# A change to a kernel

A Trainium2 kernel in raw Bass. Each change is traced through the code before it is run; then its result is given, and at the end why.

## The inputs

From the reference program:

~~~python
kernel_name = 'mk_decoder_preln_d2_seqx_r4_7da46f'
~~~

The reference program's inputs, by name, type and shape:

~~~text
x: float32 [2, 1024, 256]
ctx_1024: float32 [2, 154, 256]
mask_BxSxS2_bk1: bool [2, 1024, 154]
L0_attn_Wq: float32 [256, 512]
L0_attn_Wk: float32 [256, 1024]
L0_attn_Wv: float32 [256, 512]
L0_attn_Wb: float32 [256, 8]
L0_attn_Wa: float32 [256, 4]
L0_attn_Wg: float32 [256, 256]
L0_attn_Wo: float32 [256, 256]
L0_attn_A_log: float32 [4]
L0_attn_dt_bias: float32 [4]
L0_attn_wq_conv: float32 [512, 4]
L0_attn_wk_conv: float32 [1024, 4]
L0_attn_wv_conv: float32 [512, 4]
L0_attn_o_norm_weight: float32 [64]
L0_xattn_Wq: float32 [1024, 256]
L0_xattn_bq: float32 [1024]
L0_xattn_Wkv: float32 [2048, 256]
L0_xattn_bkv: float32 [2048]
L0_xattn_Wo: float32 [256, 1024]
L0_xattn_bo: float32 [256]
L0_ffn_Wg: float32 [256, 8]
L0_ffn_W1: float32 [8, 256, 1024]
L0_ffn_b1: float32 [8, 1024]
L0_ffn_W2: float32 [8, 1024, 256]
L0_ffn_b2: float32 [8, 256]
L1_attn_Wqkv: float32 [768, 256]
L1_attn_Wproj: float32 [256, 256]
L1_attn_bproj: float32 [256]
L1_xattn_Wq: float32 [256, 256]
L1_xattn_bq: float32 [256]
L1_xattn_Wk: float32 [256, 256]
L1_xattn_bk: float32 [256]
L1_xattn_Wv: float32 [256, 256]
L1_xattn_bv: float32 [256]
L1_xattn_Wo: float32 [256, 256]
L1_xattn_bo: float32 [256]
L1_ffn_gate_w: float32 [32, 256]
L1_ffn_gate_bias: float32 [32]
L1_ffn_expert_gate: float32 [32, 128, 256]
L1_ffn_expert_up: float32 [32, 128, 256]
L1_ffn_expert_down: float32 [32, 256, 128]
L1_ffn_shared_gate: float32 [256, 256]
L1_ffn_shared_up: float32 [256, 256]
L1_ffn_shared_down: float32 [256, 256]
~~~

## The kernel

This version passes the check below. Parts that the changes do not touch are left out, as marked.

~~~python
from contextlib import ExitStack
import numpy as np
import concourse.bass as bass
from concourse import mybir
F32 = mybir.dt.float32
F32R = mybir.dt.float32r
BF16 = mybir.dt.bfloat16
I32 = mybir.dt.int32
U8 = mybir.dt.uint8
ALU = mybir.AluOpType
ACT = mybir.ActivationFunctionType
AX = mybir.AxisListType.X
P = 128
B, T, D = 2, 1024, 256
NT = B * T // P
TB = T // P
KD = D // P
S2 = 154
HALF = S2 // 2
# ... lines 20 to 22 left out
R = P // B
CT = R // NH
NC = T // CT
NB = 8
BT_ = T // NB
CB = BT_ // CT
NCH = (H * DK + NH * H * DK + NH * H * DV) // P
LEVELS = [1, 2, 4, 8, 16, 32]
XH, XD = 16, 64
NE0, FF, CAP = 8, 1024, 512
DIGIT = 3
AH, AD, WIN = 16, 16, 128
NE1, TOPK, NG, TOPG, FI, RSCALE = 32, 8, 4, 2, 128, 2.5
NSH = 2
# ... lines 37 to 64 left out
    at, n = {}, 0
    for k, a in c.items():
        at[k] = (n, a.shape[1])
# ... lines 68 to 79 left out
class Count:
    def __init__(self, sem):
        self.sem, self.n, self.at = sem, 0, {}
    def mark(self, *step):
        self.n += 1
        self.at[step] = self.n
class Bank:
    def __init__(self, ap, filled, emptied):
        self.ap, self.filled, self.emptied, self.n, self.at = ap, filled, emptied, 0, {}
    def turn(self, *step):
        self.n += 1
        self.at[step] = self.n
class Engine:
    def __init__(self, e, own):
        self.e, self.own, self.n, self.known = e, own, 0, {}
    def wait_ge(self, sem, value):
        if value > self.known.get(id(sem), 0):
            self.e.wait_ge(sem, value)
            self.known[id(sem)] = value
# ... lines 99 to 105 left out
def program(nc, a, out, stages="ABCDEF"):
    _, at, _, _ = constant_arrays()
    with ExitStack() as ctx:
        def sem(name):
            return ctx.enter_context(nc.semaphore(name))
        def sb(name, shape, dt=F32, ctx=ctx):
            return ctx.enter_context(nc.sbuf_tensor(name, shape, dt))
# ... lines 113 to 115 left out
        X = sb("X", [P, NT, D])
# ... lines 117 to 124 left out
        wa = sb("wa", [P, 8192])
        XT = sb("XT", [P, KD, B * T])
        ctxT, b_bk, c_wg = sb("ctxT", [P, KD, B * S2]), sb("b_bk", [P, XH * XD // P]), sb("c_wg", [P, KD, 32])
        around_c = ctx.enter_context(ExitStack())
        wb = sb("wb", [P, 8192], ctx=around_c)
# ... lines 130 to 135 left out
        x_back = [sem(f"x_back{i}") for i in range(NT // 2)]
        x_in = [sem(f"x_in{i}") for i in range(4)]
        x_done = {}
# ... lines 139 to 145 stand in the diff
                tiles = slice(i * NT // 4, (i + 1) * NT // 4)
                y.e.dma_start(X[:, tiles, :], a["x"].rearrange("b (t p) d -> p (b t) d", p=P)[:, tiles, :]).then_inc(x_in[i], 16)
            load_x(0)
# ... lines 149 to 154 left out
        def weight_view(name, w, lo, part=P):
            k, n = a[name].shape[0] // part, a[name].shape[1]
            return w[0:part, lo:lo + k * n].rearrange("p (k n) -> p k n", k=k), lo + k * n
        def by_rows(name, part=P):
            return a[name].rearrange("(k p) n -> p k n", p=part)
# ... lines 160 to 162 left out
        def fence(e, k):
# ... lines 164 to 167 left out
            else:
                for done, value in x_done[stages[stages.index(k) - 1]]:
                    e.wait_ge(done, value)
# ... lines 171 to 192 left out
        def ln_filled(e, k, n2):
            e.wait_ge(ln_home[k, n2].filled, ln_home[k, n2].at["ln", k, n2])
        def ln_emptied(e, k, n2):
            e.wait_ge(ln_home[k, n2].emptied, ln_home[k, n2].at["ln", k, n2])
        def out_emptied(e, k, n):
            e.wait_ge(out_home[k, n].emptied, out_home[k, n].at[k, "out", n])
        def place_of(k, n2):
            return ln_places.index((k, n2)) % 2
        def ln_dve(v, s):
            what, k, n2 = s
            tiles = (2 * n2, 2 * n2 + 1)
            if what == "stat":
                for n in tiles:
                    v.step(v.e.bn_stats(stats[:, n, :], X[:, n, :]))
# ... lines 207 to 209 left out
                i.then_inc(ln_var.sem, 1)
            elif what == "norm":
                i = ln_places.index((k, n2))
# ... lines 213 to 219 stand in the diff
                                          ALU.subtract, ALU.mult)
                i.then_inc(xn_ready.sem, 1)
        def ln_pool(g, s):
# ... lines 223 to 229 left out
        def ln_pe(t, s):
            _, k, n2 = s
            b = ln_home[k, n2]
            t.wait_ge(ident_in, 16)
            t.wait_ge(xn_ready.sem, xn_ready.at[k, n2])
            t.wait_ge(b.emptied, b.at["ln", k, n2] - 1)
# ... lines 236 to 240 left out
        def ln_act(c, s):
# ... lines 242 to 244 left out
            c.e.activation(XT[:, :, n2 * 2 * P:(n2 + 1) * 2 * P], b.ap.rearrange("p (k c) -> p k c", k=KD),
                           ACT.Copy).then_inc(b.emptied, 1)
        def stage_a(sx):
            t_ = lambda name, shape, dt=F32: sb("a_" + name, shape, dt, ctx=sx)
            wqkv, lo = weight_view("a_wqkv", wa, 0)
            wba, lo = weight_view("a_wba", wa, lo)
            wg, lo = weight_view("a_wg", wa, lo)
            wo, lo = weight_view("a_wo", wa, lo)
            spare = {"wa": [wa, lo], "wb": [wb, 0]}
            def place(home, *shape):
                w, first = spare[home]
# ... lines 256 to 345 left out
            for t in range(-2, NC + 4):
                C, A_, B_ = t, t + 1, t + 2
# ... lines 348 to 457 left out
            last = ("conv", NB - 1, tiles[-1])
# ... lines 459 to 468 left out
            def sync(y):
# ... lines 470 to 478 left out
                for n in range(NB):
                    part = slice(n * CB * H, (n + 1) * CB * H)
# ... lines 481 to 492 left out
            def tensor(t):
                for s in order:
# ... lines 495 to 509 left out
                    elif what == "z":
# ... lines 511 to 514 left out
                        for c in range(CP):
                            for j in range(KD):
                                for bb in range(B):
                                    first = bb * T + c * R
# ... lines 519 to 690 left out
            def vector(v):
                par = const("par")
                for s in order:
# ... lines 694 to 699 left out
                    if what == "conv":
                        _, n, c = s
                        A_ = acc_of(n, c)
# ... lines 703 to 711 left out
                    elif what == "gates":
# ... lines 713 to 728 left out
                        else:
# ... lines 730 to 739 left out
                            first, second = (by_parity(eKd)[both(q)] for q in range(B))
# ... lines 741 to 746 left out
                    elif what == "small":
                        n = s[1]
                        cs = slice(n * CB, (n + 1) * CB)
                        C = cn[:, n % 2]
# ... lines 751 to 983 left out
                        g_.e.tensor_tensor(e_, e_, const("after").unsqueeze(1).broadcast_to([P, CB * H, R]),
                                           ALU.add).then_inc(shifted.sem, 1)
# ... lines 986 to 1029 left out
        def stage_b(sx):
            t_ = lambda name, shape, dt=F32: sb("b_" + name, shape, dt, ctx=sx)
            MT, QB, NPB = XH * XD // P, 2 * P, 4
            U = NT * XH // 4
            bq, bk = t_("bq", [P, MT]), b_bk
# ... lines 1035 to 1064 stand in the diff
                    order += [("out", n)] + [("stat", "C", n // 2)] * (n % 2)
                for what, first in (("norm", 12), ("ln", 13)):
                    n2 = (u - first) // 8
                    order += [(what, "C", n2)] * ((u - first) % 8 == 0 and 0 <= n2 < NT // 2 - 1)
            at, turns = {}, 0
            for s in order:
                k = ("B",) + s
                what = s[0]
# ... lines 1073 to 1080 stand in the diff
                        biased.mark(s[1])
                    continue
                if what == "score":
                    max_ready.mark(s[1])
# ... lines 1085 to 1088 left out
                if what == "key":
                    i = s[1] % 4
                else:
                    i = 4 + turns % 4
# ... lines 1093 to 1105 stand in the diff
            emptied = lambda e, *s: e.wait_ge(at[s].emptied, at[s].at[("B",) + s])
            free = lambda e, *s: e.wait_ge(at[s].emptied, at[s].at[("B",) + s] - 1)
            rows = lambda par: slice(par * XD, (par + 1) * XD)
            pair = lambda ap: ap[:, 0:2 * S2].rearrange("p (h n) -> p h n", h=2)
# ... lines 1110 to 1116 left out
            def sync(y):
                y.e.dma_start(ctxT[:, :, :], a["ctxT"].rearrange("(k p) n -> p k n", p=P)).then_inc(k_in, 16)
                y.e.dma_start(bk[:, :], a["b_bk"]).then_inc(k_in, 16)
                for used, value in wqkv_used:
                    y.wait_ge(used, value)
                y.e.dma_start(wk, by_rows("b_wk")).then_inc(k_in, 16)
                y.e.dma_start(wv, by_rows("b_wv")).then_inc(v_in, 16)
                fence(y, "B")
                y.e.dma_start(bv[:, :], on_all("b_bv")).then_inc(v_in, 16)
                y.e.dma_start(wq, by_rows("b_wq")).then_inc(q_in, 16)
# ... lines 1127 to 1132 stand in the diff
                    if what == "key":
                        m = s[1]
                        t.wait_ge(k_in, 48)
                        free(t, *s)
# ... lines 1137 to 1140 left out
                    elif what == "ln":
                        ln_pe(t, s)
                    elif what == "value":
                        _, bb, hf, n = s
                        first = bb * S2 + hf * HALF
                        t.wait_ge(v_in, 32)
                        free(t, *s)
                        for j in range(KD):
                            i = t.e.matmul(b.ap[0:HALF, :], ctxT[:, j, first:first + HALF], wv[:, j, n * 512:(n + 1) * 512],
                                           start=j == 0, stop=j == KD - 1, skip_group_check=True)
# ... lines 1151 to 1162 stand in the diff
                        n, q = unit(u)
                        bb = n // TB
                        emptied(t, "query", n // 2, 2 * q)
                        emptied(t, "query", n // 2, 2 * q + 1)
                        for m in range(MT - 4, MT):
# ... lines 1168 to 1170 left out
                        for j in range(2):
                            for par in range(2):
                                m, r = 2 * q + j, rows(par)
                                i = t.e.matmul(pair(b[par].ap)[:, j, :], Q[n // 2 % 2][r, m, n % 2 * P:(n % 2 + 1) * P],
                                               KT[r, m, bb * S2:(bb + 1) * S2], start=True, stop=True,
                                               tile_position=(par * XD, 0), skip_group_check=True)
                                if j:
                                    i.then_inc(b[par].filled, 1)
                    elif what == "turn":
                        _, u, par = s
                        t.wait_ge(scaled.sem, scaled.at[u,])
# ... lines 1182 to 1186 left out
                    elif what == "mix":
                        u = s[1]
                        n, q = unit(u)
                        emptied(t, "turn", u, 0)
                        emptied(t, "turn", u, 1)
                        for w in (2, 3):
                            emptied(t, "value", 1, w // 2, w % 2)
                        free(t, *s)
                        for j in range(2):
                            for hf in range(2):
                                for par in range(2):
                                    i = t.e.matmul(b.ap[rows(par), j * P:(j + 1) * P], V[:, n // TB, hf, 4 * q + 2 * j + par, :],
                                                   PT[2 * (u % 2) + par][:, j, hf, :], start=hf == 0, stop=hf == 1,
                                                   tile_position=(0, par * XD), skip_group_check=True)
                        i.then_inc(b.filled, 1)
                    elif what == "out":
# ... lines 1203 to 1212 stand in the diff
                for s in order:
                    what, b = s[0], at.get(s)
                    if what in ("stat", "norm"):
                        if s[1] == "C" and what == "stat":
# ... lines 1217 to 1222 stand in the diff
                    elif what == "value":
                        _, bb, hf, n = s
                        v.wait_ge(v_in, 32)
                        filled(v, *s)
                        v.e.tensor_tensor(V[:, bb, hf, n * 8:(n + 1) * 8, 0:XD],
                                          b.ap[0:HALF, :].rearrange("p (h d) -> p h d", d=XD),
                                          bv[0:HALF, n * 512:(n + 1) * 512].rearrange("p (h d) -> p h d", d=XD),
                                          ALU.add).then_inc(b.emptied, 1)
                    elif what == "score":
# ... lines 1232 to 1237 left out
                        i.then_inc(max_ready.sem, 1)
                    elif what == "scale":
                        u = s[1]
                        if u >= NPB:
                            v.wait_ge(scaled.sem, scaled.at[u - NPB,])
                        scores_emptied(v, u)
                        v.e.reciprocal(rec[:, u % NPB], total[:, u % NPB]).then_inc(inverted.sem, 1)
                    elif what == "turn":
                        _, u, par = s
                        if u > 1:
# ... lines 1248 to 1253 stand in the diff
                        filled(v, *s)
                        v.e.tensor_tensor(X[:, n, :], X[:, n, :], b.ap[:, 0:D], ALU.add).then_inc(b.emptied, 1)
            def scalar(c):
                fence(c, "B")
                c.wait_ge(k_in, 48)
                for s in order:
                    what, b = s[0], at.get(s)
                    if what == "key":
# ... lines 1262 to 1269 stand in the diff
                        filled(c, *s)
                        if n2 > 1:
                            scores_filled(c, 8 * (n2 - 1) - 1)
                        c.e.activation(Q[n2 % 2][:, m, :], b.ap[:, 0:QB], ACT.Identity, bias=bq[:, m:m + 1],
                                       scale=XD ** -0.5).then_inc(b.emptied, 1)
                    elif what == "exp":
                        u = s[1]
                        if u >= NPB:
                            filled(c, "turn", u - NPB, 1)
                            c.wait_ge(inverted.sem, inverted.at[u - NPB,])
                        c.wait_ge(max_ready.sem, max_ready.at[u,])
                        for par in range(2):
                            half = at["score", u][par]
                            for j in range(2):
                                i = c.e.activation(Pm[u % NPB][:, par, j, :], pair(half.ap)[:, j, :], ACT.Exp,
                                                   bias=mx[:, u % NPB, par, j:j + 1], accum_out=total[:, u % NPB, par, j:j + 1])
                            i.then_inc(half.emptied, 1)
                    elif what == "mix":
                        u = s[1]
                        n, q = unit(u)
# ... lines 1290 to 1302 stand in the diff
                        p_ = Pm[u % NPB][:].rearrange("p a b n -> p (a b) n")
                        g.e.tensor_tensor(p_, p_, bc(rec[:, u % NPB].rearrange("p a b -> p (a b)"), S2),
                                          ALU.mult).then_inc(scaled.sem, 1)
                    elif s[0] == "bias":
                        n2 = s[1]
                        g.wait_ge(q_in, 64)
                        g.wait_ge(xn_ready.sem, xn_ready.at["B", n2])
                        both = X[:, 2 * n2:2 * n2 + 2, :]
                        g.e.tensor_tensor(both, both, bo[:, :].unsqueeze(1).broadcast_to([P, 2, D]), ALU.add).then_inc(biased.sem, 1)
            return tensor, vector, scalar, gpsimd, sync
        def stage_c(sx):
# ... lines 1314 to 1320 left out
            NU, NW, NR, FH, HW = 4 * NE0, 4, 8, FT // 4, 1024
            raw = [wa[:, i * HW:(i + 1) * HW] for i in range(NR)]
            wp = [t_(f"wp{i}", [P, 2, HW], F32R) for i in range(NW)]
            whole = lambda part: part.bitcast(F32)
# ... lines 1325 to 1348 left out
            v_in, g_in, x_out, iota_ready = weights_in["C"], sem("c_router_in"), sem("c_x_out"), sem("c_iota_ready")
            wt_in = [sem(f"c_expert_in{i}") for i in range(NR)]
# ... lines 1351 to 1354 left out
            counted, tied, chosen, coded, index_ready, weighed, high_done, split_done, ex_high, used, low_done, hidden, turned, listed = (
                Count(sem("c_" + n)) for n in names)
# ... lines 1357 to 1421 left out
            filled = lambda e, *s: e.wait_ge(at[s].filled, at[s].at[("C",) + s])
            emptied = lambda e, *s: e.wait_ge(at[s].emptied, at[s].at[("C",) + s])
            free = lambda e, *s: e.wait_ge(at[s].emptied, at[s].at[("C",) + s] - 1)
            down_filled = lambda e, e_, half: e.wait_ge(banks[3 + half].filled, banks[3 + half].at["C", "down", e_])
            down_emptied = lambda e, e_, half: e.wait_ge(banks[3 + half].emptied, banks[3 + half].at["C", "down", e_])
            def fetch(y, u):
                e_, cols = u // 4, slice(u % 4 * FF // 4, (u % 4 + 1) * FF // 4)
                y.e.dma_start(w1(raw[u % NR]), a["c_w1"][e_][:, cols].rearrange("(k p) n -> p k n", p=P)).then_inc(wt_in[u % NR], 16)
                y.e.dma_start(w2(raw[u % NR]), a["c_w2"][e_][cols, :].rearrange("(f p) n -> p f n", p=P)).then_inc(wt_in[u % NR], 16)
# ... lines 1431 to 1436 left out
            def split(e, u):
                done = split_done if on_pool(u) else low_done
                e.wait_ge(done.sem, done.at[u,])
# ... lines 1440 to 1450 stand in the diff
                    out_emptied(y, "B", 2 * n2 + 1)
                    y.e.dma_start(dram(summed, n2), X[:, 2 * n2:2 * n2 + 2, :]).then_inc(x_out, 16)
                    y.wait_ge(xn_ready.sem, xn_ready.at["C", n2])
                    y.e.dma_start(dram(normed, n2), xn[:, place_of("C", n2)]).then_inc(stored[place_of("C", n2)], 16)
# ... lines 1455 to 1458 left out
                for u in range(NR, NU):
                    split(y, u - NR)
                    fetch(y, u)
                y.wait_ge(scattered, 16 * SB * NE0)
                for n2 in range(NT // 2):
                    y.e.dma_start(X[:, 2 * n2:2 * n2 + 2, :], dram(summed, n2)).then_inc(x_back[n2], 16)
            def three(t, out_, lhsT, rhs, first, last):
                for n, (x, y) in enumerate(((1, 0), (0, 1), (0, 0))):
                    i = t.e.matmul(out_, lhsT[x], rhs[y], start=first and n == 0, stop=last and n == 2, skip_group_check=True)
                return i
            def tensor(t):
                for s in order:
# ... lines 1471 to 1476 left out
                    if what == "down":
# ... lines 1478 to 1480 left out
                        for m in range(SB):
                            half = banks[3 + m // 2]
                            if f == 0 and m % 2 == 0:
                                t.wait_ge(half.emptied, half.at["C", "down", e_] - 1)
                            cols = slice(m * P, (m + 1) * P)
# ... lines 1486 to 1534 left out
                    elif what == "up":
# ... lines 1536 to 1541 left out
                        cols = slice(f % FH * P, (f % FH + 1) * P)
# ... lines 1543 to 1546 left out
            def rank(v, b):
                part = lambda lo: b.ap[:, lo:lo + P].rearrange("p (e n) -> p e n", e=NE0)
# ... lines 1549 to 1553 left out
            def vector(v):
                fence(v, "C")
                for s in order:
# ... lines 1557 to 1626 left out
                    elif what == "split" and not on_pool(s[1]):
                        u = s[1]
                        v.wait_ge(high_done.sem, high_done.at[u,])
                        v.e.tensor_tensor(wp[u % NW][:, 1], raw[u % NR], whole(wp[u % NW][:, 0]),
                                          ALU.subtract).then_inc(low_done.sem, 1)
                    elif what == "turn":
                        _, e_, m = s
                        v.wait_ge(ex_high.sem, ex_high.at[e_, m])
                        cols = slice(m * P, (m + 2) * P)
                        v.e.tensor_tensor(exT[e_ % 2][:, 1, :, cols], b.ap.rearrange("p (k c) -> p k c", k=KD),
                                          whole(exT[e_ % 2][:, 0, :, cols]), ALU.subtract).then_inc(b.emptied, 1)
                    elif what == "up":
# ... lines 1639 to 1643 left out
                        v.e.tensor_tensor(hp[j % NH_][:, 1], b.ap, whole(hp[j % NH_][:, 0]), ALU.subtract).then_inc(b.emptied, 1)
# ... lines 1645 to 1659 left out
            def scalar(c):
                fence(c, "C")
                for s in order:
# ... lines 1663 to 1665 left out
                    elif what == "logits":
                        filled(c, *s)
                        c.e.activation(ST[:, :], b.ap, ACT.Exp, scale=-1.0).then_inc(b.emptied, 1)
                    elif what == "split":
                        u = s[1]
                        c.wait_ge(wt_in[u % NR], 32 * (u // NR + 1))
                        if u >= NW:
                            down_part(c, last_part(u - NW))
                        c.e.activation(wp[u % NW][:, 0], raw[u % NR], ACT.Copy).then_inc(high_done.sem, 1)
                    elif what == "turn":
# ... lines 1676 to 1680 left out
                        c.e.activation(exT[e_ % 2][:, 0, :, m * P:(m + 2) * P], b.ap.rearrange("p (k c) -> p k c", k=KD),
                                       ACT.Copy).then_inc(ex_high.sem, 1)
                    elif what == "up":
# ... lines 1684 to 1690 left out
                        c.e.activation(b.ap, b.ap, ACT.Gelu, bias=b1[:, j:j + 1]).then_inc(hidden.sem, 1)
            def gpsimd(g):
# ... lines 1693 to 1697 left out
                for s in order:
                    if s[0] == "flip":
# ... lines 1700 to 1703 left out
                        g.step(g.e.tensor_tensor(rest[:], S[:], info[:, :, :, 2], ALU.subtract)); g.settle()
                        g.step(g.e.tensor_copy(info[:, :, :, 3], rest[:])); g.settle()
                        g.step(g.e.tensor_tensor(rest[:], rest[:], info[:, :, :, 3], ALU.subtract)); g.settle()
                        g.e.tensor_copy(info[:, :, :, 4], rest[:]).then_inc(listed.sem, 1)
                    elif s[0] == "split" and on_pool(s[1]):
                        u = s[1]
                        g.wait_ge(high_done.sem, high_done.at[u,])
                        g.e.tensor_tensor(wp[u % NW][:, 1], raw[u % NR], whole(wp[u % NW][:, 0]),
                                          ALU.subtract).then_inc(split_done.sem, 1)
                    elif s[0] == "pick":
                        e_ = s[1]
                        g.wait_ge(index_ready.sem, index_ready.at[e_,])
                        for i in range(2):
                            g.wait_ge(stored[i], 16 * (NT // 4))
                        if e_ > 1:
                            filled(g, "turn", e_ - 2, 0)
                            filled(g, "turn", e_ - 2, 2)
                        for m in range(SB):
                            g.e.indirect_dma_start(ex[e_ % 2][:, m, :], None, normed,
                                                   bass.IndirectOffsetOnAxis(idx[:, e_, m:m + 1], 0),
# ... lines 1724 to 1736 left out
        def stage_d(sx):
# ... lines 1738 to 1740 left out
            wqkv, lo = weight_view("d_wqkv", wd, 0)
            wo, lo = weight_view("d_wo", wd, lo)
# ... lines 1743 to 1749 left out
            raw, rot = t_("raw", [P, 2 * D]), t_("rot", [P, 2 * D])
# ... lines 1751 to 1754 left out
            AOT = [t_(f"AOT{i}", [P, KD, P]) for i in range(2)]
            w_in = weights_in["D"]
            cleared, window_ready = sem("d_cleared"), sem("d_window_ready")
            max_ready, rotated, biased = (Count(sem("d_" + n)) for n in ("max_ready", "rotated", "biased"))
# ... lines 1759 to 1816 left out
            of = lambda g, r: (g % 2) * 4 + r
# ... lines 1818 to 1820 left out
            def tensor(t):
                for s in order:
# ... lines 1823 to 1829 left out
                    if what in ("project", "values"):
                        n = s[1]
                        lo, hi = (0, 2 * D) if what == "project" else (2 * D, 3 * D)
# ... lines 1833 to 1903 left out
            def vector(v):
                v.wait_ge(const_in, 48)
                fence(v, "D")
                for s in order:
# ... lines 1908 to 1917 left out
                    elif what == "score":
                        _, g, r = s
                        lo = P if len(tiles(g // 2)) == 1 else 0
# ... lines 1921 to 1924 left out
                    elif what == "turn" and s[2] > 1:
                        _, g, r = s
                        lo = P if len(tiles(g // 2)) == 1 else 0
# ... lines 1928 to 1954 left out
            def scalar(c):
                fence(c, "D")
                for s in order:
# ... lines 1958 to 1976 left out
                    elif what == "keys" and s[2] == 0:
# ... lines 1978 to 1982 left out
                        c.e.activation(QT[:, :, n % 3, :], b.ap.rearrange("p (m c) -> p m c", m=NQ4), ACT.Copy,
                                       scale=AD ** -0.5).then_inc(b.emptied, 1)
                    elif what == "exp":
                        _, g, r = s
                        b = at["score", g, r]
                        lo = P if len(tiles(g // 2)) == 1 else 0
# ... lines 1989 to 1991 left out
                        for j in range(2):
                            i = c.e.activation(Pm[of(g, r)][:, j, lo:], pair(b.ap)[:, j, lo:], ACT.Exp,
                                               bias=mx[:, of(g, r), j:j + 1])
                        i.then_inc(b.emptied, 1)
                    elif what == "turn" and s[2] < 2:
                        _, g, r = s
                        lo = P if len(tiles(g // 2)) == 1 else 0
# ... lines 1999 to 2053 left out
                        g.wait_ge(xn_ready.sem, xn_ready.at["D", n2])
# ... lines 2055 to 2057 left out
        def stage_e(sx):
            t_ = lambda name, shape, dt=F32: sb("e_" + name, shape, dt, ctx=sx)
            MT, NPB = AH * 32 // P, 8
            G = 2 * NT
            wq, lo = weight_view("e_wq", wb, 0)
            wk, lo = weight_view("e_wk", wb, lo)
            wv, lo = weight_view("e_wv", wb, lo)
            wo, lo = weight_view("e_wo", wb, lo)
# ... lines 2066 to 2075 left out
            AOT = [t_(f"AOT{i}", [P, KD, P]) for i in range(2)]
# ... lines 2077 to 2275 left out
            def scalar(c):
                fence(c, "E")
                c.wait_ge(w_in, 144)
                for s in order:
                    what, b = s[0], at.get(s)
                    if what == "key":
                        filled(c, *s)
                        c.e.activation(KT[:, s[1], :], b.ap[:, 0:B * S2], ACT.Identity,
                                       bias=bk[:, s[1]:s[1] + 1]).then_inc(b.emptied, 1)
                    elif what == "ln":
                        ln_act(c, s)
                    elif what == "query":
# ... lines 2288 to 2293 left out
                        c.e.activation(Q[n4 % 2][:, m, :], b.ap, ACT.Identity, bias=bq[:, m:m + 1],
                                       scale=sc).then_inc(b.emptied, 1)
# ... lines 2296 to 2336 left out
        def stage_f(sx):
            t_ = lambda name, shape, dt=F32: sb("f_" + name, shape, dt, ctx=sx)
            NEX, NR, NQ = NE1 + NSH, 5, NT // 4
# ... lines 2340 to 2342 left out
            XH, XL = (t_(name, [P, KD, B * T], F32R) for name in ("XH", "XL"))
            Wp = [t_(f"wp{i}", [P, 2, 3 * D], F32R) for i in range(2)]
            whole = lambda part: part.bitcast(F32)
# ... lines 2346 to 2356 left out
            high_done, split_done, x_high, x_low, high_ready, parts_ready = (
# ... lines 2358 to 2409 left out
            def fetch(y, j):
                e_ = expert[j]
                y.e.dma_start(wr[j % NR][:, 0:2 * D].rearrange("p (k n) -> p k n", k=4),
                              a["f_gu"][e_].rearrange("(k p) n -> p k n", p=P)).then_inc(wr_in[j % NR], 16)
                y.e.dma_start(wr[j % NR][:, 2 * D:3 * D], a["f_d"][e_]).then_inc(wr_in[j % NR], 16)
# ... lines 2415 to 2423 left out
            def three(t, out_, lhsT, rhs, k, nk):
                for n, (x, y) in enumerate(((1, 0), (0, 1), (0, 0))):
                    i = t.e.matmul(out_, lhsT[x], rhs[y], start=n == 0 and k == 0, stop=n == 2 and k == nk - 1,
                                   skip_group_check=True)
                return i
            def tensor(t):
                for s in order:
# ... lines 2431 to 2449 left out
                    elif what == "up":
# ... lines 2451 to 2456 left out
                        for b, lo in zip(pair(p), (0, D)):
                            t.wait_ge(b.emptied, b.at["F", "up", p] - 1)
                            for k in range(KD):
                                cols = slice(lo + k * FI, lo + (k + 1) * FI)
                                i = three(t, b.ap, (wp[:, 0, cols], wp[:, 1, cols]), (XH[:, k, tok], XL[:, k, tok]), k, KD)
                            i.then_inc(b.filled, 1)
                    elif what == "down":
# ... lines 2464 to 2467 left out
                        for m in range(2):
                            cols = slice((2 * half + m) * P, (2 * half + m + 1) * P)
# ... lines 2470 to 2522 left out
            def vector(v):
                fence(v, "F")
                for s in order:
# ... lines 2526 to 2528 left out
                    elif what == "high":
                        tok = slice(s[1] * 4 * P, (s[1] + 1) * 4 * P)
                        v.wait_ge(x_high.sem, x_high.at[s[1],])
                        v.e.tensor_tensor(XL[:, :, tok], XT[:, :, tok], whole(XH[:, :, tok]), ALU.subtract).then_inc(x_low.sem, 1)
                    elif what == "route":
                        route(v, s[1])
                    elif what == "up":
# ... lines 2536 to 2545 left out
                        v.e.tensor_tensor(hp[i][:, 1], hid[i][:, :], whole(hp[i][:, 0]), ALU.subtract).then_inc(parts_ready.sem, 1)
                    elif what == "down":
# ... lines 2548 to 2552 left out
                        for m in range(2):
                            n = p % 4 * 4 + 2 * half + m
                            part = b.ap[:, m * D:(m + 1) * D]
# ... lines 2556 to 2560 left out
            def scalar(c):
                fence(c, "F")
                for s in order:
                    what, b = s[0], at.get(s)
                    if what == "split":
                        j = s[1]
                        c.wait_ge(wr_in[j % NR], 32 * (j // NR + 1))
# ... lines 2568 to 2570 left out
                        c.e.activation(Wp[j % 2][:, 0], wr[j % NR], ACT.Copy).then_inc(high_done.sem, 1)
                    elif what == "ln":
                        ln_act(c, s)
                    elif what == "high":
# ... lines 2575 to 2577 left out
                        c.e.activation(XH[:, :, tok], XT[:, :, tok], ACT.Copy).then_inc(x_high.sem, 1)
                    elif what == "logits":
                        filled(c, *s)
                        c.e.activation(ST[:, :], b.ap, ACT.Exp, scale=-1.0).then_inc(b.emptied, 1)
                    elif what == "up":
# ... lines 2583 to 2593 left out
                        c.e.activation(hp[i][:, 0], hid[i][:, :], ACT.Copy).then_inc(high_ready.sem, 1)
            def gpsimd(g):
                fence(g, "F")
                for s in order:
                    if s[0] == "stat":
                        ln_pool(g, s)
                    if s[0] != "split":
                        continue
                    j = s[1]
                    g.wait_ge(high_done.sem, high_done.at[j,])
                    g.e.tensor_tensor(Wp[j % 2][:, 1], wr[j % NR], whole(Wp[j % 2][:, 0]), ALU.subtract).then_inc(split_done.sem, 1)
            return tensor, vector, scalar, gpsimd, sync
# ... lines 2606 to 2612 stand in the diff
            elif k == "D":
                wb = sb("wb_d", [P, 3072], ctx=around_c)
                ahead = {"mask8": sb("e_mask8", [P, NT, S2], U8, around_c), "keep": sb("e_keep", [P, NT, S2], F32, around_c),
                         "bq": sb("e_bq", [P, AH * 32 // P], F32, around_c), "bk": sb("e_bk", [P, AH * 32 // P], F32, around_c),
                         "bv": sb("e_bv", [P, D], F32, around_c), "bo": sb("e_bo", [P, D], F32, around_c),
                         "in": weights_in["E"], "keep_ready": sem("e_keep_ready")}
            with ExitStack() as sx:
                parts.append(stage[k](sx))
# ... lines 2621 to 2623 left out
        def _(e):
            t = Engine(e, own["pe"])
            for part in parts:
# ... lines 2627 to 2643 left out
        def _(e):
# ... lines 2645 to 2648 left out
            for done, value in x_done[stages[-1]]:
                y.wait_ge(done, value)
            for n in range(NT):
                e.dma_start(out.rearrange("b (t p) d -> p (b t) d", p=P)[:, n, :], X[:, n, :]).then_inc(out_written, 16)
            e.wait_ge(out_written, 16 * NT)
def lay_out(i):
    f = np.ascontiguousarray
    wide, _, masks, small = constant_arrays()
# ... lines 2657 to 2663 left out
    cols = lambda v: v.reshape(-1, P).T
# ... lines 2665 to 2704 left out
~~~

## The check

Each version is built for the chip and then run in the instruction-level simulator with its race detector on. The run must end, and the outputs must be finite and agree with the reference within bounds. A version can fail by a data race, a semaphore race, a deadlock, NaN or inf, wrong values, a read of memory that it has not written, or a refusal by the build. The simulator fills memory that was never written with NaN and refuses most reads of bytes that still belong to an earlier tile. The race detector takes semaphore waits and drains, with what follows from them, as order. Queue order serves between TensorE's matmuls and transposes, except in the row-tile case below; on another engine it does not order a compute instruction's write after an earlier compute instruction's read, whatever the distance. It also counts as data races, when nothing orders them, two engines on one PSUM bank and 32-partition quadrant, reads included; two matmuls from different row tiles of one tiling mode into one bank and quadrant; and two Pool instructions in which different Q7 cores both read or both write the same 16 partitions, the cores being counted from each operand's start partition. A wait on an engine's compute instruction covers its earlier compute instructions. Most reads of SBUF or PSUM bytes last written under another tensor's name are refused, padding included.

## Change 1, to the kernel above

~~~diff
--- before.py
+++ after.py
@@ -139,7 +139,7 @@
         ln_var, ln_rstd, xn_ready = (Count(sem(n)) for n in ("ln_var", "ln_rstd", "xn_ready"))
         ln_home, ln_places, out_home = {}, [], {}
         stored = [sem(f"normed_out{i}") for i in range(2)]
-        wqkv_used, values_used = [], []
+        wqkv_used, values_used, b_split = [], [], []
         weights_in = {k: sem(f"weights_{k}_in") for k in stages if k != "F"}
         def load_constants(y):
             def load_x(i):
@@ -213,7 +213,7 @@
                 if i > 1:
                     ln_filled(v, *ln_places[i - 2])
                     if ln_places[i - 2][0] == "C":
-                        v.wait_ge(stored[i % 2], 16 * (ln_places[i - 2][1] // 2 + 1))
+                        v.wait_ge(stored[i % 2], 16 * sum(of == "C" for of, _ in ln_places[i % 2:i - 1:2]))
                 v.wait_ge(ln_rstd.sem, ln_rstd.at[k, n2])
                 for m, n in enumerate(tiles):
                     i = v.e.tensor_scalar(xn[:, place_of(k, n2), m, :], X[:, n, :], mv[:, n, 0:1], rs[:, 1, n:n + 1],
@@ -1035,30 +1035,38 @@
             bv, bo = t_("bv", [P, XH * XD]), t_("bo", [P, D])
             wk, lo = weight_view("b_wk", wa, 0)
             wv, lo = weight_view("b_wv", wa, lo)
-            wq, lo = weight_view("b_wq", wb, 0)
-            wo, lo = weight_view("b_wo", wb, lo)
+            wqh, wql = (t_(n, [P, KD, XH * XD], F32R) for n in ("wqh", "wql"))
+            woh, wol = (t_(n, [P, MT, D], F32R) for n in ("woh", "wol"))
+            wq, lo = weight_view("b_wq", wa, lo)
+            wo, lo = weight_view("b_wo", wa, lo)
+            XH_, XL_ = ([t_(f"X{n}{i}", [P, KD, QB], F32R) for i in range(2)] for n in "HL")
+            whole = lambda part: part.bitcast(F32)
             KT = t_("KT", [P, MT, B * S2])
             V = t_("V", [HALF, B, 2, XH, XD])
             Q = [t_(f"Q{i}", [P, MT, QB]) for i in range(2)]
             Pm = [t_(f"P{i}", [P, 2, 2, S2]) for i in range(NPB)]
             PT = [t_(f"PT{i}", [HALF, 2, 2, P]) for i in range(NPB)]
             mx, total, rec = (t_(n, [P, NPB, 2, 2]) for n in ("mx", "total", "rec"))
-            AOT = [t_(f"AOT{i}", [P, MT, P]) for i in range(2)]
+            AOTh, AOTl = ([t_(f"AOT{n}{i}", [P, MT, P], F32R) for i in range(2)] for n in "hl")
             k_in, v_in, q_in = sem("b_keys_in"), sem("b_values_in"), weights_in["B"]
             bq_scaled = sem("b_bq_scaled")
-            max_ready, inverted, scaled, biased = (Count(sem("b_" + n)) for n in ("max_ready", "inverted", "scaled", "biased"))
+            max_ready, inverted, scaled, biased, w_high, w_low, out_high, x_high = (
+                Count(sem("b_" + n)) for n in ("max_ready", "inverted", "scaled", "biased", "w_high", "w_low", "out_high", "x_high"))
+            pieces = [tuple(w[:, :, i * QB:(i + 1) * QB] for w in (wq, wqh, wql)) for i in range(4)]
+            pieces += [tuple(w[:, 2 * i:2 * i + 2, :] for w in (wo, woh, wol)) for i in range(4)]
             unit = lambda u: (u // 4, u % 4)
             order = [("key", m) for m in range(MT)]
             order += [("stat", "B", i) for i in range(NT // 2)] + [("norm", "B", 0), ("ln", "B", 0), ("norm", "B", 1)]
             for i in range(MT):
-                order += [("value", i // 4, i // 2 % 2, i % 2)] + [("ln", "B", i + 1)] * (i + 1 < NT // 2)
-                order += [("norm", "B", i + 2)] * (i + 2 < NT // 2) + [("query", 0, i)]
+                order += [("value", i // 4, i // 2 % 2, i % 2)] + [("ln", "B", i + 1)] * (i < 1)
+                order += [("split", i), ("norm", "B", i + 2)][:1 + (i < 1)] + [("query", 0, i)]
             for u in range(U + 5):
                 n2, m = u // 8, u % 8
                 order += [("score", u)] * (u < U) + [("exp", u - 1)] * (0 <= u - 1 < U)
                 order += [("turn", u - 2, par) for par in range(2)] * (0 <= u - 2 < U) + [("scale", u - 1)] * (0 <= u - 1 < U)
                 order += [("mix", u - 3)] * (0 <= u - 3 < U)
                 order += [("query", n2 + 1, m)] * (n2 + 1 < NT // 2)
+                order += [("norm", "B", n2 + 2)] * (m == 3 and 0 < n2 < NT // 2 - 2) + [("ln", "B", n2 + 2)] * (m == 4 and n2 < NT // 2 - 2)
                 order += [("bias", n2)] * (m == 0 and n2 < NT // 2)
                 if u % 4 == 3 and u > 4:
                     n = (u - 4) // 4
@@ -1073,8 +1081,11 @@
                 if what in ("stat", "norm"):
                     plan_ln(s)
                     continue
-                if what in ("exp", "scale", "bias"):
-                    if what == "scale":
+                if what in ("exp", "scale", "bias", "split"):
+                    if what == "split":
+                        w_high.mark(s[1])
+                        w_low.mark(s[1])
+                    elif what == "scale":
                         inverted.mark(s[1])
                         scaled.mark(s[1])
                     elif what == "bias":
@@ -1093,13 +1104,18 @@
                     turns += 1
                 if what == "ln":
                     plan_ln(s, banks[i])
+                    if s[1] == "B":
+                        x_high.mark(s[2])
                     continue
                 banks[i].turn(*k)
                 at[s] = banks[i]
+                if what == "mix":
+                    out_high.mark(s[1])
                 if what == "out":
                     out_home["B", s[1]] = banks[i]
             s = ("value", 1, 1, 1)
             values_used.append((at[s].filled, at[s].at[("B",) + s]))
+            b_split.append((w_low.sem, w_low.at[7,]))
             last = at["out", NT - 1]
             x_done["B"] = [(last.emptied, last.at["B", "out", NT - 1])]
             filled = lambda e, *s: e.wait_ge(at[s].filled, at[s].at[("B",) + s])
@@ -1127,6 +1143,10 @@
                 y.e.dma_start(bq[:, :], a["b_bq"]).then_inc(q_in, 16)
                 y.e.dma_start(wo, by_rows("b_wo")).then_inc(q_in, 16)
                 y.e.dma_start(bo[:, :], on_all("b_bo")).then_inc(q_in, 16)
+            def three(t, out_, lhsT, rhs, first, last):
+                for n, (x, y) in enumerate(((1, 0), (0, 1), (0, 0))):
+                    i = t.e.matmul(out_, lhsT[x], rhs[y], start=first and n == 0, stop=last and n == 2, skip_group_check=True)
+                return i
             def tensor(t):
                 for s in order:
                     what, b = s[0], at.get(s)
@@ -1151,12 +1171,13 @@
                         i.then_inc(b.filled, 1)
                     elif what == "query":
                         _, n2, m = s
-                        t.wait_ge(q_in, 64)
+                        t.wait_ge(w_low.sem, w_low.at[m // 2,])
                         ln_emptied(t, "B", n2)
                         free(t, *s)
+                        cols, x = slice(m * P, (m + 1) * P), [part[n2 % 2] for part in (XH_, XL_)]
                         for j in range(KD):
-                            i = t.e.matmul(b.ap[:, 0:QB], wq[:, j, m * P:(m + 1) * P], XT[:, j, n2 * QB:(n2 + 1) * QB],
-                                           start=j == 0, stop=j == KD - 1, skip_group_check=True)
+                            i = three(t, b.ap[:, 0:QB], (wqh[:, j, cols], wql[:, j, cols]), [part[:, j, :] for part in x],
+                                      j == 0, j == KD - 1)
                         i.then_inc(b.filled, 1)
                     elif what == "score":
                         u = s[1]
@@ -1203,10 +1224,11 @@
                         n = s[1]
                         for q in range(4):
                             emptied(t, "mix", 4 * n + q)
+                        t.wait_ge(w_low.sem, w_low.at[7,])
                         free(t, *s)
                         for m in range(MT):
-                            i = t.e.matmul(b.ap[:, 0:D], AOT[n % 2][:, m, :], wo[:, m, :], start=m == 0, stop=m == MT - 1,
-                                           skip_group_check=True)
+                            i = three(t, b.ap[:, 0:D], (AOTh[n % 2][:, m, :], AOTl[n % 2][:, m, :]), (woh[:, m, :], wol[:, m, :]),
+                                      m == 0, m == MT - 1)
                         i.then_inc(b.filled, 1)
             def vector(v):
                 fence(v, "B")
@@ -1217,6 +1239,12 @@
                             emptied(v, "out", 2 * s[2])
                             emptied(v, "out", 2 * s[2] + 1)
                         ln_dve(v, s)
+                    elif s[:2] == ("ln", "B"):
+                        n2 = s[2]
+                        home = ln_home["B", n2]
+                        v.wait_ge(x_high.sem, x_high.at[n2,])
+                        v.e.tensor_tensor(XL_[n2 % 2][:, :, :], home.ap.rearrange("p (k c) -> p k c", k=KD),
+                                          whole(XH_[n2 % 2][:, :, :]), ALU.subtract).then_inc(home.emptied, 1)
                     elif s == ("query", 0, 0):
                         v.wait_ge(q_in, 64)
                         v.e.tensor_scalar(bq[:, :], bq[:, :], XD ** -0.5, None, ALU.mult).then_inc(bq_scaled, 1)
@@ -1248,6 +1276,13 @@
                             filled(v, "mix", u - 2)
                         filled(v, *s)
                         v.e.tensor_copy(PT[2 * (u % 2) + par][:], square(b.ap)).then_inc(b.emptied, 1)
+                    elif what == "mix":
+                        u = s[1]
+                        n, q = unit(u)
+                        part = slice(2 * q, 2 * q + 2)
+                        v.wait_ge(out_high.sem, out_high.at[u,])
+                        v.e.tensor_tensor(AOTl[n % 2][:, part, :], b.ap[:, 0:2 * P].rearrange("p (m c) -> p m c", m=2),
+                                          whole(AOTh[n % 2][:, part, :]), ALU.subtract).then_inc(b.emptied, 1)
                     elif what == "out":
                         n = s[1]
                         v.wait_ge(biased.sem, biased.at[n // 2,])
@@ -1262,8 +1297,19 @@
                         filled(c, *s)
                         c.e.activation(KT[:, s[1], :], b.ap[:, 0:B * S2], ACT.Identity,
                                        bias=bk[:, s[1]:s[1] + 1]).then_inc(b.emptied, 1)
+                    elif s[:2] == ("ln", "B"):
+                        n2 = s[2]
+                        ln_filled(c, "B", n2)
+                        if n2 > 1:
+                            filled(c, "query", n2 - 2, MT - 1)
+                        c.e.activation(XH_[n2 % 2][:, :, :], ln_home["B", n2].ap.rearrange("p (k c) -> p k c", k=KD),
+                                       ACT.Copy).then_inc(x_high.sem, 1)
                     elif what == "ln":
                         ln_act(c, s)
+                    elif what == "split":
+                        raw, high, low = pieces[s[1]]
+                        c.wait_ge(q_in, 64)
+                        c.e.activation(high, raw, ACT.Copy).then_inc(w_high.sem, 1)
                     elif what == "query":
                         _, n2, m = s
                         c.wait_ge(bq_scaled, 1)
@@ -1290,13 +1336,17 @@
                         if n > 1:
                             filled(c, "out", n - 2)
                         filled(c, *s)
-                        c.e.activation(AOT[n % 2][:, 2 * q:2 * q + 2, :], b.ap[:, 0:2 * P].rearrange("p (m c) -> p m c", m=2),
-                                       ACT.Copy).then_inc(b.emptied, 1)
+                        c.e.activation(AOTh[n % 2][:, 2 * q:2 * q + 2, :], b.ap[:, 0:2 * P].rearrange("p (m c) -> p m c", m=2),
+                                       ACT.Copy).then_inc(out_high.sem, 1)
             def gpsimd(g):
                 fence(g, "B")
                 for s in order:
                     if s[0] == "stat":
                         ln_pool(g, s)
+                    elif s[0] == "split":
+                        raw, high, low = pieces[s[1]]
+                        g.wait_ge(w_high.sem, w_high.at[s[1],])
+                        g.e.tensor_tensor(low, raw, whole(high), ALU.subtract).then_inc(w_low.sem, 1)
                     elif s[0] == "scale":
                         u = s[1]
                         g.wait_ge(inverted.sem, inverted.at[u,])
@@ -1440,11 +1490,9 @@
             last_part = lambda u: (u + 1) * FH - 1
             def sync(y):
                 y.e.dma_start(wg[:, :, :], by_rows("c_wg")).then_inc(g_in, 16)
-                for u in range(NR // 2, NR):
-                    fetch(y, u)
-                for u in range(NR // 2):
-                    for values, count in values_used:
-                        y.wait_ge(values, count)
+                for u in range(NR):
+                    for used_, count in (values_used if u < NR // 2 else b_split):
+                        y.wait_ge(used_, count)
                     fetch(y, u)
                 for n2 in range(NT // 2):
                     out_emptied(y, "B", 2 * n2)
@@ -2606,7 +2654,7 @@
         stage = {"A": stage_a, "B": stage_b, "C": stage_c, "D": stage_d, "E": stage_e, "F": stage_f}
         parts = []
         for k in stages:
-            if k in "CF":
+            if k in "BCF":
                 around_c.close()
             if k == "C":
                 wd = sb("wd", [P, KD * 4 * D], ctx=around_c)
~~~

### Trace

1. Hunks in order.
 - `b_split` list added.
 - Norm wait on `stored[i % 2]`: the count becomes the number of C entries among earlier places of the same parity.
 - Stage B buffers: `wq`, `wo` move from `wb` to `wa`; new F32R `wqh/wql/woh/wol`, `XH_/XL_`, `AOTh/AOTl`; counters `w_high, w_low, out_high, x_high`; `pieces`.
 - Order: `split` entries; B norms 3 to 7 and lns 2 to 7 move later, into the `u` loop.
 - Plan: marks for the new counters, `b_split` gets `w_low` 7.
 - PE: `three` for `query` and `out`, waiting on `w_low`.
 - DVE: `ln` B and `mix` low parts. ACT: high parts and `split`. Pool: `split` low parts.
 - Stage C sync: fetches u = 0..7 in order, behind `values_used` or `b_split`.
 - `around_c` closes at B as well.

2. Space inside `wa`. `wk`, `wv`, `wq` take 2·1024 = 2048 words each, and `wo` takes 8·256 = 2048. The sum is 8192, exactly `[P, 8192]`. `wq` and `wo` are loaded after `fence(y, "B")`, so stage A's use is over where that fence covers it.

3. SBUF total. New: 16 KiB for wqh/wql, 16 for woh/wol, 8 for XH_/XL_, 8 more for AOT; minus 32 KiB of `wb`. Net +16 KiB. Constants and other lines are left out, so no total can be formed.

4. Does C's fetch overwrite `wq`/`wo` while they are read? `raw[4..7]` cover words 4096..8191. Their readers are now ACT (`activation(high, raw...)`) and Pool (`tensor_tensor(low, raw, ...)`). Pool waits `w_high` for each piece, and sync waits `w_low.at[7,]`, which covers all eight pieces on both engines. Units 0..3 still wait for the last `value` matmul. Closed.

5. Query path. Pieces 0..3 each hold 256 columns of `wq`; m uses piece m // 2. Query (0,0) needs `w_low` 1 and `split` 0 precedes it; query (0,7) needs piece 3, issued at i = 3. `out` needs piece 7. The F32R operands come from ACT, DVE and Pool writes into F32R tensors, and every half is written before PE reads it. No cycle: ACT splits wait only for `q_in` 64, which is four DMAs.

6. `XH_/XL_` reuse. ACT at ln n2 waits `filled(c, "query", n2 - 2, MT - 1)`; DVE waits `x_high`, which follows from that, before overwriting `XL_`. PE waits `ln_emptied(t, "B", n2)`, incremented by DVE after its bank read, which itself follows the ACT read. Two engines do not meet on the bank: ACT finishes, then DVE starts, then the bank is released.

7. `AOTh/AOTl`. ACT waits `out` n-2 filled, then writes and increments `out_high`; DVE waits for it, writes low and empties the bank. PE `out` waits all four `mix` emptied. Ordered.

8. Is the freed `wb` area safe? Stage B's first writes there stand behind the `fence` of sync, DVE, ACT and Pool. What `x_done["A"]` holds is left out; the overlay is of the same kind as B's tiles over A's own.

9. Norm placement. `place_of` is `ln_places.index((k, n2)) % 2`, so the sequence matters.
 - B0, B1 come before the value loop; B2 comes at i = 0, since `[:1 + (i < 1)]` keeps the norm only there.
 - In the `u` loop, B norms come at m = 3 for n2 = 1..5: B3 at u=11, B4 at 19, B5 at 27, B6 at 35, B7 at 43.
 - C norms come at u = 12, 20, 28, 36, 44, 52, 60: C0..C6. C7 is outside B.
 - Sequence: B0 B1 B2 B3 C0 B4 C1 B5 C2 B6 C3 B7 C4 C5 C6, then C7. If `plan_ln` appends at `ln` instead, B3..B7 at u = 12, 20, ..., 44 and C0.. at u = 13, 21, ... give the same sequence.
 - Relative indices of C0..C7: 4, 6, 8, 10, 12, 13, 14, 15. Parities: 0,0,0,0,0,1,0,1.
 
 Earlier stages can only shift all parities alike, because their norms all stand before B0.

10. Does the changed norm wait match this? For C4 at index 12, `ln_places[10]` is C3, and the slice `[0:11:2]` holds C0..C3, giving 64. Sync increments `stored[0]` for exactly those four by then, each behind an output already finished. B4 at index 5 follows B3 and needs no `stored` wait. This consumer was adapted properly.

11. What other consumer counts `stored`? Sync increments it in `y.e.dma_start(dram(normed, n2), xn[:, place_of("C", n2)]).then_inc(stored[place_of("C", n2)], 16)`, eight times in all. Pool's `pick` is untouched:
 `for i in range(2): g.wait_ge(stored[i], 16 * (NT // 4))`
 NT = 2·1024 // 128 = 16, so each semaphore must reach 64, that is four stores each.
 Old order: B0..B7 all preceded C0, C sat on eight consecutive places, and each parity got four stores. The constant agreed.
 New order: one parity gets C0, C1, C2, C3, C4, C6 = 96; the other gets C5 and C7 = 32. Pool waits for 64 on the second and never sees it.

12. Could that shortfall be made up? C0..C4 share one parity, so whatever lies between C6 and C7, at most three stores remain for the other, 48 at most. Lines 1455 to 1458 and 1724 to 1736 are left out, but the printed old count used exactly four per place, so no extra increment is indicated.

13. Consequence. The first `pick` never issues its gather, so the expert tokens never reach `ex`, the `turn` transposes have no input, and sync can never get past its wait on `scattered` at `16 * SB * NE0`. Stage C cannot finish and the output is never written.

14. Weighing. The B-stage accesses followed are ordered by explicit waits, and the space total is open. The unsatisfiable Pool wait holds on every schedule. The forecast is a hang at the first `pick` of stage C.

Verdict before the run: it deadlocks (chance of passing: 4 in 100).

### Result

The version deadlocked.

~~~text
DeadlockException: Deadlock detected!
simulate(): machine quiescent with 35 timeline(s) still parked — deadlock:
  core 0 I-10267: parked on SemWait { wait: SyncWait { sync_type: semaphore, id: 195, ant_name: Some("c_gathered0"), wait_mode: sem_ge_imm, wait_value: Some(64), wait_reg: None }, receive_overhead_ns: 29 }
  core 0 I-24063: parked on SemWait { wait: SyncWait { sync_type: semaphore, id: 206, ant_name: Some("c_ex_high"), wait_mode: sem_ge_imm, wait_value: Some(1), wait_reg: None }, receive_overhead_ns: 7 }
[cut]
~~~

## Trying a fix

Step 11 found it: `pick` waits for 64 on both `stored` semaphores, which now end at 96 and 32. The parked waits, `c_gathered0` for 64 and `c_ex_high` for 1, belong to the gathers and split behind it; the message is cut after two.

~~~diff
--- before.py
+++ after.py
@@ -1763,5 +1763,5 @@
                         g.wait_ge(index_ready.sem, index_ready.at[e_,])
                         for i in range(2):
-                            g.wait_ge(stored[i], 16 * (NT // 4))
+                            g.wait_ge(stored[i], 16 * sum(of == "C" for of, _ in ln_places[i::2]))
                         if e_ > 1:
                             filled(g, "turn", e_ - 2, 0)
~~~

Each wait now asks for exactly the stores of its place, 96 and 32 together covering all eight, so the gathers can start only after all of `normed` has landed. The plans of all stages are built before the engine code is emitted, so `ln_places` is complete. SBUF is unchanged. The remaining risk is a race the hang hid, likely in left-out loads over the freed `wb` area or a left-out use of `stored`. Chance of passing: 82 in 100.

The patched version passed the check.

The run confirms that the patched version ends with correct values and no race; it was not run on a chip. The patch cures the fault: `pick` still awaits all eight stores, no order is added and the new LayerNorm order stays. No printed line shows another place to mend. The left-out race named as a risk did not appear. That the `c_gathered0` wait belongs to the gathers rests on its name, since no printed line uses it.

## Why change 1 failed

The rule is the code's own arithmetic: a wait for at least a count is met only if the increments of its semaphore reach that count. In the earlier kernel the C norms took eight consecutive places, so each parity got four stores and `16 * (NT // 4)` was right. A chip would hang too: the Trainium skill's page on debugging hangs lists unsatisfiable semaphore waits as a cause.

The trace in hindsight. The forecast was right. Step 11 decided it, on the norm sequence recounted in step 9. Step 10 holds as well: the slice up to index 10 has four C entries, 64, and the norm wait was adapted while `pick` was not.

Step 3 left the space total open and step 8 rested on the left-out contents of `x_done["A"]`. The failing version built and ran as far as stage C, and the patched version keeps both layouts and passes, so neither doubt was a fault under this check. Step 12 set the left-out lines aside by the old count of four per place; the patch, which counts one store per C pair, passed and so agrees with it. The trace named no second fault, and the run showed none.

To carry over. When a change reorders work that takes alternating buffer slots, recount every wait on the per-slot semaphores, including those in untouched consumers whose constant assumes an even split between the slots.
